# A change to a kernel

A Trainium2 kernel in Tile for eight cores. Each change is traced through the code before it is run; then its result is given, and at the end why.

## The inputs

From the reference program:

~~~python
kernel_name = 'mk_decoder_preln_d1_seqx_r4_139960'
~~~

The reference program's inputs, by name, type and shape, before any split over the cores:

~~~text
x: bfloat16 [8, 112, 512]
ctx_2048: bfloat16 [8, 375, 512]
L0_attn_W_K: bfloat16 [16, 128, 512]
L0_attn_W_Q: bfloat16 [16, 128, 512]
L0_attn_W_V: bfloat16 [16, 128, 512]
L0_attn_W_O: bfloat16 [512, 2048]
L0_xattn_Wq: bfloat16 [512, 512]
L0_xattn_Wk: bfloat16 [512, 512]
L0_xattn_Wv: bfloat16 [512, 512]
L0_ffn_gate_w: bfloat16 [8, 512]
L0_ffn_expert_gate: bfloat16 [8, 352, 512]
L0_ffn_expert_up: bfloat16 [8, 352, 512]
L0_ffn_expert_down: bfloat16 [8, 512, 352]
L0_ffn_shared_gate: bfloat16 [704, 512]
L0_ffn_shared_up: bfloat16 [704, 512]
L0_ffn_shared_down: bfloat16 [512, 704]
~~~

## The kernel

This version passes the check below. Parts that the changes do not touch are left out, as marked.

~~~python
from concourse import bass, mybir
from concourse.kernels.custom_comms.mesh import (
    tile_mesh_allgather_device,
    tile_mesh_alltoall_device,
)
from concourse.masks import make_identity
A = ("core_a", "core_b", "hbm")
BF = mybir.dt.bfloat16
F32 = mybir.dt.float32
U32 = mybir.dt.uint32
I32 = mybir.dt.int32
SEED = float(0x5F3759DF - 0x400000)
ACT = mybir.ActivationFunctionType
OP = mybir.AluOpType
AX = mybir.AxisListType
G8 = [list(range(8))]
PE_ = {mybir.EngineType.PE}
ALL3 = {mybir.EngineType.PE, mybir.EngineType.DVE, mybir.EngineType.Activation}
ALL4 = {mybir.EngineType.PE, mybir.EngineType.DVE, mybir.EngineType.Activation, mybir.EngineType.Pool}
T = 112
D = 512
M = 375
KT = 125
I = 352
CAP = 64
BOUND = 4.0
ISH = 88
NEG = -1.0e10 / 128.0**0.5
# ... lines 29 to 43 left out
def kernel(tc, ins, outs):
    nc = tc.nc
    V, S, P, TE = nc.vector, nc.scalar, nc.gpsimd, nc.tensor
    with tc.sbuf_pool(name="sb", bufs=1) as sb:
        def tl(shape, dt, name, tag=None, bufs=1):
            return sb.tile(shape, dt, name=name, tag=tag or name, bufs=bufs)
        n_ps = [0]
        cur = [None]
        def ptile(shape, dt, name, tag, bufs):
            n_ps[0] += 1
            return cur[0].tile(shape, dt, name=f"{name}_{n_ps[0]}", tag=tag, bufs=bufs)
        def pbk(shape, dt, name):
            return ptile(shape, dt, name, "bk", 8)
        n_st = [0]
        def st():
            n_st[0] += 1
            return f"s{n_st[0]}"
        n_ev = [0]
        def evac(out, in_, eng=None):
            if eng is None:
                eng = "v" if n_ev[0] % 2 == 0 else "s"
                n_ev[0] += 1
            if eng == "v":
                V.tensor_copy(out=out, in_=in_)
            else:
                S.copy(out=out, in_=in_)
        xb = tl([T, D], BF, "xb")
# ... lines 71 to 77 left out
        for i, k in enumerate(("q", "k", "v")):
            nc.sync.dma_start(out=xw_n[:, i, :], in_=ins[f"L0_xattn_W{k}"][:, :])
        ctx_n = tl([KT, 3, D], BF, "ctxn")
        nc.sync.dma_start(out=ctx_n[:], in_=ins["ctx_2048"][0].rearrange("(k p) d -> p k d", p=KT))
        wz = tl([128, D], BF, "wz")
        V.memset(wz[:].bitcast(F32), 0.0)
# ... lines 84 to 92 left out
        S.activation(out=warm[:], in_=warm[:], func=ACT.Exp)
        kpad = tl([KT, 3, 32, 32], BF, "kpad")
        V.memset(kpad[:].rearrange("p k h d -> p (k h d)").bitcast(F32), 0.0)
        V.memset(kpad[:, :, :, 16:17], 1.0)
        vaug = tl([KT, 3, 32, 32], BF, "vaug")
        S.mul(out=vaug[:].rearrange("p k h d -> p (k h d)").bitcast(F32), in_=warm[0:KT, :].to_broadcast([KT, 1536]), mul=0.0)
        def rsqrt(y, hx, tmp):
            return [
                lambda: V.tensor_scalar(out=y.bitcast(I32), in0=hx.bitcast(I32), scalar1=-0.5, scalar2=SEED, op0=OP.mult, op1=OP.add),
                lambda: V.tensor_tensor(out=tmp, in0=y, in1=y, op=OP.mult),
                lambda: V.tensor_tensor(out=tmp, in0=tmp, in1=hx, op=OP.mult),
                lambda: V.scalar_tensor_tensor(out=tmp, in0=tmp, scalar=5.0 / 3.0, in1=tmp, op0=OP.subtract, op1=OP.mult),
                lambda: V.scalar_tensor_tensor(out=y, in0=tmp, scalar=1.25, in1=y, op0=OP.add, op1=OP.mult),
            ]
        A2A, AG = {"rearrange": "R P S F -> S P R F"}, {"repeat": "R p f -> S p R f"}
        def exchange(outs, n, stream=None):
            return tc.collective(replica_groups=G8, shared_outs=outs, sems=n, stream=stream or st())
        def send(cc, i, out, in_, kind):
            cc.wait_inc(cc.sems[i], cc.remote_dma_broadcast_einops(out, in_, remote_sem=cc.sems[i], **kind), acquire=[out])
        def layernorm(src, name, st=None):
            if st is None:
                st = tl([T, 6], F32, f"st{name}")
                V.bn_stats(out=st[:], in_=src)
# ... lines 116 to 124 left out
        def transpose_tokens(xn, name):
            pt = pbk([128, 4, T], BF, f"pt{name}")
            for c in range(4):
                TE.transpose(pt[:, c, :], xn[:, c * 128:(c + 1) * 128], ident[0:T, 0:T])
            xt = tl([128, 4, T], BF, f"xt{name}")
            V.tensor_copy(out=xt[:], in_=pt[:])
            return xt
        with tc.psum_pool(name="ps1", bufs=1) as ps1:
            cur[0] = ps1
            with tc.manual_schedule(engines=ALL4):
                pw = pbk([128, 512], F32, "pwz")
                def warm_up(n, first=False, last=False):
                    for i in range(n):
                        TE.matmul(pw[:], lhsT=wz[:, 0:128], rhs=wz[:], start=first and i == 0, stop=last and i == n - 1)
# ... lines 139 to 147 left out
                def w_trans(i, eng):
                    pt = pbk([128, 4, 256], BF, "ptw")
                    for h in range(2):
                        for c in range(4):
                            TE.transpose(pt[:, c, h * 128:(h + 1) * 128], wqkv_n[i][:, h, c * 128:(c + 1) * 128], ident[:])
                    w = tl([128, 4, 256], BF, f"w{i}T")
                    evac(w[:], pt[:], eng)
                    wT.append(w)
# ... lines 156 to 159 left out
                w_trans(1, "v")
                pt = pbk([128, 3, 4, 64], BF, "ptx")
                for w in (1, 0, 2):
                    for c in range(4):
# ... lines 164 to 170 left out
                def late(t, first, src, gate):
                    P.tensor_copy(out=first, in_=gate)
                    nc.sync.dma_start(out=t, in_=src)
# ... lines 174 to 193 left out
                P.memset(ones[:], 1.0)
                nbound = tl([KT, 1], F32, "nbound")
                P.memset(nbound[:], -BOUND)
                iota8 = tl([T, 8], F32, "iota8")
# ... lines 198 to 203 left out
                def a_qk(h):
                    for w, dst, sc in ((wT[0], qT, 128.0**-0.5), (wT[1], kT, None)):
                        for half in range(2):
# ... lines 207 to 215 left out
                            o = dst[:, h, half * 448:half * 448 + 448]
                            if sc is None:
                                evac(o, pp[:], "sv"[half])
                            elif half == 0:
                                S.mul(out=o, in_=pp[:], mul=sc)
                            else:
                                V.tensor_scalar_mul(out=o, in0=pp[:], scalar1=sc)
                def a_v():
                    for bp in range(4):
                        pp = pbk([T, 512], F32, "pv")
                        for j in range(2):
                            for c in range(4):
                                TE.matmul(pp[:, j * 256:j * 256 + 256], lhsT=xnTv[:, bp * 2 + j, c, :], rhs=wT[2][:, c, :], start=c == 0, stop=c == 3)
                        evac(vtok[:, bp * 2:bp * 2 + 2, :, 0:128], pp[:].rearrange("p (b h f) -> p b h f", b=2, h=2), "sv"[bp % 2])
                def sl(g, j):
                    a = (g % 2) * 4 + j
                    return slice(a * T, a * T + T)
                pes, zns = {}, {}
                rcs = tl([T, 16], F32, "rcs")
                def a_s2(g):
                    h = g // 2
                    pST = pbk([T, 4, T], F32, "pST")
                    for j in range(4):
                        TE.matmul(pST[:, j, :], lhsT=kT[:, h, sl(g, j)], rhs=qT[:, h, sl(g, j)], start=True, stop=False)
                        TE.matmul(pST[:, j, :], lhsT=mask[:], rhs=ident[0:T, 0:T], start=False, stop=True)
                    pe = tl([T, 4, T], BF, f"pe{g}", tag="pe", bufs=4)
                    S.activation(out=pe[:], in_=pST[:], func=ACT.Exp)
                    pes[g] = pe
                def a_s3(g):
# ... lines 245 to 247 left out
                    for u in range(2):
# ... lines 249 to 253 left out
                        if u == 0:
                            V.tensor_tensor(out=zn[:, 0:2, :], in0=pz[:, :, 0:128], in1=rc.unsqueeze(2).to_broadcast([T, 2, 128]), op=OP.mult)
                        else:
                            for i in range(2):
                                S.mul(out=zn[:, 2 + i, :], in_=pz[:, i, 0:128], mul=rc[:, i:i + 1])
                def a_s4(g):
                    h = g // 2
                    pt = pbk([128, 4, T], BF, "ptz")
                    for j in range(4):
                        TE.transpose(pt[:, j, :], zns[g][:, j, :], ident[0:T, 0:T])
                    evac(zT[:, h, (g % 2) * 4:(g % 2) * 4 + 4, :], pt[:], "sv"[g % 2])
                a_qk(0)
                cT = tl([128, 4, 3, KT], BF, "cT")
                for k in range(3):
                    pt = pbk([128, 4, 128], BF, "ptc")
                    for c in range(4):
                        TE.transpose(pt[:, c, 0:KT], ctx_n[:, k, c * 128:(c + 1) * 128], ident[0:KT, 0:KT])
                    evac(cT[:, :, k, :], pt[:, :, 0:KT], "svs"[k])
                a_v()
                pt = pbk([128, 2, D], BF, "pto")
# ... lines 274 to 292 left out
                a_s3(1)
                kraw = tl([KT, 3, 32, 16], F32, "kraw", tag="xnT")
                sqk = tl([KT, 3, 32, 16], F32, "sqk")
                ssk = tl([KT, 3, 32], F32, "ssk")
                sskf = ssk[:].rearrange("p k h -> p (k h)")
                rk = tl([KT, 2, 96], F32, "rk")
                kTx = tl([128, 8, M], BF, "kTx")
                def kv_mm(k, w):
                    pp = pbk([KT, 512], F32, "pkv")
                    for c in range(4):
                        TE.matmul(pp[:].rearrange("p (r j) -> p r j", r=8), lhsT=cT[:, c, k, :], rhs=xwTv[:, :, 1 + w, c, :], start=c == 0, stop=c == 3)
                    return pp[:].rearrange("p (h d t) -> p h d t", h=16, t=2)
                def kv_out(k, w, kv, eng):
                    hs = slice(16 * w, 16 * w + 16)
                    evac(kraw[:, k, hs], kv[:, :, :, 0], eng)
                    evac(vaug[:, k, hs, 0:16], kv[:, :, :, 1], eng)
                def kv_proj(k):
                    kv_out(k, 0, kv_mm(k, 0), "s")
                    kv_out(k, 1, kv_mm(k, 1), "v")
                def k_square(k):
                    S.activation(out=sqk[:, k], in_=kraw[:, k], func=ACT.Square)
                def k_sum(k):
                    V.tensor_reduce(out=ssk[:, k, :], in_=sqk[:, k], axis=AX.X, op=OP.add)
                def k_norm(o):
                    y, hx, tmp = rk[:, 0, o], sskf[:, o], rk[:, 1, o]
                    V.tensor_scalar(out=hx, in0=hx, scalar1=16e-6, scalar2=0.5 / 2.25, op0=OP.add, op1=OP.mult)
                    return rsqrt(y, hx, tmp)
                def k_scale(k, h0, h1, eng=P):
                    eng.tensor_tensor(out=kpad[:, k, h0:h1, 0:16], in0=kraw[:, k, h0:h1], in1=rk[:, 0, k * 32 + h0:k * 32 + h1].unsqueeze(2).to_broadcast([KT, h1 - h0, 16]), op=OP.mult)
                def k_trans(k, g0, g1, pt=None):
                    pt = pbk([128, 8, 128], BF, "ptk") if pt is None else pt
                    for g in range(g0, g1):
                        TE.transpose(pt[:, g, 0:KT], kpad[:, k, 4 * g:4 * g + 4, :].rearrange("p h d -> p (h d)"), ident[0:KT, 0:KT])
                    return pt
                def k_move(k, g0, g1, eng, pt):
                    evac(kTx[:, g0:g1, k * KT:(k + 1) * KT], pt[:, g0:g1, 0:KT], eng)
            with exchange([zr[:]], 2, "z") as cc:
                with tc.manual_schedule(engines=ALL4):
# ... lines 331 to 362 left out
                            TE.transpose(pt_g[:, c, i, :], sg_n[:, i, c * 128:(c + 1) * 128], ident[0:ISH, 0:ISH])
                    sg_s = tl([128, 4 * 2 * ISH], BF, "sgs")
                    evac(sg_s[:], pt_g[:].rearrange("p c w j -> p (c w j)"), "v")
                    pt_d = pbk([ISH, D], BF, "ptsd")
                    for c in range(4):
                        TE.transpose(pt_d[:, c * 128:(c + 1) * 128], sd_n[:, c, :], ident[:])
                    sd_s = tl([ISH, D], BF, "sds")
                    kv11 = kv_mm(1, 1)
                    evac(sd_s[:], pt_d[:], "s")
                    pS = pbk([T, T], F32, "fS")
                    pST = pbk([T, T], F32, "fST")
                    pz = pbk([T, 129], F32, "fz")
                    pt = pbk([128, T], BF, "ftz")
                    kv20 = kv_mm(2, 0)
                    po = [pbk([T, 256], F32, "po") for _ in range(2)]
                    for a in range(2):
                        TE.matmul(po[a][:], lhsT=ident[0:T, 0:T], rhs=xb[:, 256 * a:256 * a + 256], start=True, stop=False)
                sbad_v = nc.values_load(sbad[0:1, 0:1], min_val=0, max_val=1)
                with tc.If(sbad_v > 0):
                    with tc.For_i(0, 8) as b:
                        fv = tl([T, 1, 2, 129], BF, "sfv")
                        nc.sync.dma_start(out=fv[:], in_=vtok[:, bass.ds(b, 1), :, :])
                        for h in range(2):
                            fq = tl([128, 1, T], BF, f"sfq{h}")
                            nc.sync.dma_start(out=fq[:], in_=qT[:, h:h + 1, bass.ds(b * T, T)])
                            fk = tl([128, 1, T], BF, f"sfk{h}")
                            nc.sync.dma_start(out=fk[:], in_=kT[:, h:h + 1, bass.ds(b * T, T)])
                            TE.matmul(pS[:], lhsT=fq[:, 0, :], rhs=fk[:, 0, :], start=True, stop=False)
                            TE.matmul(pS[:], lhsT=ident[0:T, 0:T], rhs=mask[:], start=False, stop=True)
                            ng = tl([T, 1], F32, f"sng{h}")
                            V.tensor_reduce(out=ng[:], in_=pS[:], axis=AX.X, op=OP.max, negate=True)
                            lm = tl([T, T], BF, f"slm{h}")
                            V.tensor_scalar(out=lm[:], in0=mask[:], scalar1=ng[:], scalar2=None, op0=OP.add)
                            TE.matmul(pST[:], lhsT=fk[:, 0, :], rhs=fq[:, 0, :], start=True, stop=False)
                            TE.matmul(pST[:], lhsT=lm[:], rhs=ident[0:T, 0:T], start=False, stop=True)
                            fpe = tl([T, T], BF, f"spe{h}")
                            S.activation(out=fpe[:], in_=pST[:], func=ACT.Exp)
                            TE.matmul(pz[:], lhsT=fpe[:], rhs=fv[:, 0, h, :], start=True, stop=True)
                            frc = tl([T, 1], F32, f"src{h}")
                            V.reciprocal(out=frc[:], in_=pz[:, 128:129])
                            fz = tl([T, 128], BF, f"sfz{h}")
                            V.tensor_scalar(out=fz[:], in0=pz[:, 0:128], scalar1=frc[:], scalar2=None, op0=OP.mult)
                            TE.transpose(pt[:], fz[:], ident[0:T, 0:T])
                            fzt = tl([128, 1, T], BF, f"szt{h}")
                            S.copy(out=fzt[:, 0, :], in_=pt[:])
                            nc.sync.dma_start(out=zT[:, h, bass.ds(b, 1), :], in_=fzt[:])
                with tc.manual_schedule(engines=ALL4):
                    for h in range(2):
                        send(cc, h, zr[:, h], zT[:, h], A2A)
            with tc.manual_schedule(engines=ALL4):
                sgT = tl([128, 8, 4 * 2 * ISH], BF, "sgT")
                tile_mesh_allgather_device(tc, sgT[:], sg_s[:], "R p f -> S p R f", replica_groups=G8, stream="z")
                sgTv = sgT[:].rearrange("p r (c w j) -> p r c w j", c=4, w=2)
                eg_n = tl([128, 2, 3, D], BF, "egn")
                me = nc.sync.partition_id()
                for i, k in enumerate(("gate", "up")):
                    w = ins[f"L0_ffn_expert_{k}"][bass.ds(me, 1), :, :]
                    late(eg_n[:, i, 0:2, :], eg_n[0:1, i, 0, 0:1], w[:, 0:256, :].rearrange("e (c p) d -> p (e c) d", p=128), zr[0:1, 1, 0, 0:1])
                    late(eg_n[0:96, i, 2, :], eg_n[0:1, i, 2, 0:1], w[:, 256:352, :].rearrange("e p d -> p (e d)"), zr[0:1, 1, 0, 0:1])
                ed_n = tl([128, 4, I], BF, "edn")
                late(ed_n[:], ed_n[0:1, 0, 0:1], ins["L0_ffn_expert_down"][bass.ds(me, 1), :, :].rearrange("e (c p) f -> p (e c) f", p=128), zr[0:1, 1, 0, 0:1])
                nm1 = tl([T, 1], F32, "nm1")
                V.tensor_scalar_mul(out=nm1[:], in0=mv1[:, 0:1], scalar1=-1.0)
                k_square(0)
                kv_out(1, 1, kv11, "v")
                kv_out(2, 0, kv20, "s")
                k_square(1)
                S.activation(out=sqk[:, 2, 0:16], in_=kraw[:, 2, 0:16], func=ACT.Square)
                k_sum(0)
                k_sum(1)
                V.tensor_reduce(out=ssk[:, 2, 0:16], in_=sqk[:, 2, 0:16], axis=AX.X, op=OP.add)
                for f in k_norm(slice(0, 80)):
                    f()
                k_scale(1, 0, 32)
                k_scale(2, 0, 16)
                x1 = tl([T, D], F32, "x1", tag="wQn")
                x1b = tl([T, D], BF, "x1b")
                xt2 = tl([128, 4, T], BF, "xt2")
                st2 = tl([T, 2, 6], F32, "st2")
                def out_proj(a, h):
                    for r in range(8):
                        TE.matmul(po[a][:], lhsT=zr[:, h, r, :], rhs=woTv[:, r, h, 256 * a:256 * a + 256], start=False, stop=h == 1 and r == 7)
                def x1_out(a):
                    ds_ = slice(256 * a, 256 * a + 256)
                    S.activation(out=x1b[:, ds_], in_=po[a][:], func=ACT.Identity, bias=nm1[:])
                    S.copy(out=x1[:, ds_], in_=po[a][:])
                def x1_trans(a):
                    pt = pbk([128, 2, T], BF, "pt2")
                    for c in range(2):
                        TE.transpose(pt[:, c, :], x1b[:, 256 * a + c * 128:256 * a + c * 128 + 128], ident[0:T, 0:T])
                    V.tensor_copy(out=xt2[:, 2 * a:2 * a + 2, :], in_=pt[:])
                    if a == 0:
                        k_scale(0, 0, 32, V)
                    V.bn_stats(out=st2[:, a, :], in_=x1b[:, 256 * a:256 * a + 256])
                def q_mm(u, cs):
                    for c in cs:
                        TE.matmul(pqb[u][:].rearrange("p (r j) -> p r j", r=4), lhsT=xt2[:, c, :], rhs=xwTv[:, 4 * u:4 * u + 4, 0, c, :], start=c == 0, stop=c == 3)
                out_proj(0, 0)
                out_proj(0, 1)
                out_proj(1, 0)
                x1_out(0)
                x1_trans(0)
                out_proj(1, 1)
                x1_out(1)
                pqb = [pbk([T, 256], F32, "pq") for _ in range(2)]
                pqs = [pq[:].rearrange("p (h d) -> p h d", h=16) for pq in pqb]
                pk0 = k_trans(0, 0, 8)
                x1_trans(1)
                q_mm(0, (0, 1))
                q_mm(1, (0, 1))
                q_mm(0, (2, 3))
                q_mm(1, (2, 3))
                k_move(0, 0, 8, "s", pk0)
                mv2 = tl([T, 2], F32, "mv2")
                V.bn_aggr(out=mv2[:], in_=st2[:].rearrange("p a f -> p (a f)"))
                e2 = tl([T, 1], F32, "e2")
                V.tensor_scalar(out=e2[:], in0=mv2[:, 1:2], scalar1=1e-5, scalar2=8e-6 / 36.0, op0=OP.add, op1=OP.mult)
                pk1 = k_trans(1, 0, 8)
                pk2 = k_trans(2, 0, 4)
                kv = kv_mm(2, 1)
                sq = tl([T, 32, 16], F32, "sqq", tag="wKn")
                ssq = tl([T, 32], F32, "ssq")
                rq = tl([T, 32], F32, "rq")
                rqt = tl([T, 32], F32, "rqt")
                qTx = tl([128, 8, T], BF, "qTx")
                def q_sum(u):
                    hs = slice(16 * u, 16 * u + 16)
                    V.tensor_reduce(out=ssq[:, hs], in_=sq[:, hs], axis=AX.X, op=OP.add)
                def q_norm(u):
                    hs = slice(16 * u, 16 * u + 16)
                    V.tensor_scalar(out=ssq[:, hs], in0=ssq[:, hs], scalar1=0.5 / 36.0, scalar2=e2[:], op0=OP.mult, op1=OP.add)
                    for f in rsqrt(rq[:, hs], ssq[:, hs], rqt[:, hs]):
                        f()
                    V.tensor_tensor(out=qpad[:, hs, 0:16], in0=pqs[u], in1=rq[:, hs].unsqueeze(2).to_broadcast([T, 16, 16]), op=OP.mult)
                def q_trans(u, pt):
                    for g in range(4):
                        TE.transpose(pt[:, g, :], qpad[:, 16 * u + 4 * g:16 * u + 4 * g + 4, :].rearrange("p h d -> p (h d)"), ident[0:T, 0:T])
                    return pt
                def q_move(u, pt):
                    evac(qTx[:, 4 * u:4 * u + 4, :], pt[:], "v")
                for u in range(2):
                    S.activation(out=sq[:, 16 * u:16 * u + 16], in_=pqs[u], func=ACT.Square)
                q_sum(0)
                q_norm(0)
                ptq = q_trans(0, pbk([128, 4, T], BF, "ptq"))
                q_sum(1)
                q_move(0, ptq)
                q_norm(1)
                sdT = tl([ISH, 8, D], BF, "sdT")
                tile_mesh_allgather_device(tc, sdT[:], sd_s[:], "R p f -> S p R f", replica_groups=G8, stream="z")
                k_move(1, 0, 8, "s", pk1)
                k_move(2, 0, 4, "s", pk2)
                kv_out(2, 1, kv, "s")
                x1c = tl([T, D], F32, "x1c", tag="won")
                P.tensor_scalar(out=x1c[:], in0=x1[:], scalar1=mv1[:, 0:1], scalar2=None, op0=OP.subtract)
        with tc.psum_pool(name="ps2", bufs=1, reuse_waits="tile") as ps2:
            cur[0] = ps2
            x2 = tl([T, D], F32, "x2", tag="wVn")
            st3 = tl([T, 2, 6], F32, "st3")
            def x_probs(kt_, q, bias, pe, u):
                pST = ptile([KT, 2, 512], F32, "xST", "xs", 2)
                for k in range(3):
                    for i2 in range(2):
                        i = 2 * u + i2
                        TE.matmul(pST[:, i2, k * T:(k + 1) * T], lhsT=kt_[32 * i:32 * i + 32, k * KT:(k + 1) * KT], rhs=q[32 * i:32 * i + 32, :], start=True, stop=True, tile_position=(32 * i, 0))
                S.activation(out=pe[:, 2 * u:2 * u + 2].rearrange("p i k t -> p i (k t)"), in_=pST[:, :, 0:3 * T], func=ACT.Exp, bias=bias)
            def x_values(va, pe):
                po = ptile([128, T], F32, "po", "po", 1)
                for k in range(3):
                    for i in range(4):
                        TE.matmul(po[32 * i:32 * i + 32, :], lhsT=va[:, k, i, :], rhs=pe[:, i, k, :], start=k == 0, stop=k == 2, tile_position=(0, 32 * i))
                ob = tl([128, T], BF, f"xob{n_ps[0]}", tag="xob", bufs=2)
                V.tensor_copy(out=ob[:], in_=po[:])
                return ob
            PIECE = ((0, 6), (6, 8))
            x2b = tl([T, D], BF, "x2b")
            def x_finish(n, pt):
                g0, g1 = PIECE[n]
                nh = 4 * (g1 - g0)
                ds_ = slice(g0 * 64, g1 * 64)
                p = pt[:, g0:g1, :].rearrange("p g (i d) -> p (g i) d", i=4)
                rc = tl([T, 24], F32, f"xrc{n}")
                at = tl([T, 24, 16], F32, f"xat{n}")
                af = at[:, 0:nh, :].rearrange("p h d -> p (h d)")
                eng = P if n == 0 else V
                return [
                    lambda: V.reciprocal(out=rc[:, 0:nh], in_=p[:, :, 16]),
                    lambda: V.tensor_tensor(out=at[:, 0:nh, :], in0=p[:, :, 0:16], in1=rc[:, 0:nh].unsqueeze(2).to_broadcast([T, nh, 16]), op=OP.mult),
                    lambda: V.tensor_tensor(out=x2b[:, ds_], in0=x1c[:, ds_], in1=af, op=OP.add),
                    lambda: eng.tensor_tensor(out=x2[:, ds_], in0=x1[:, ds_], in1=af, op=OP.add),
                    lambda: V.bn_stats(out=st3[:, n, :], in_=x2[:, ds_]),
                ]
            mv3 = tl([T, 2], F32, "mv3")
            rs3 = tl([T, 2], F32, "rs3")
            nmr = tl([T, 2], F32, "nmr")
            def ln3():
                V.bn_aggr(out=mv3[:], in_=st3[:].rearrange("p a f -> p (a f)"))
                V.tensor_scalar_add(out=rs3[:, 0:1], in0=mv3[:, 1:2], scalar1=1e-5)
                P.tensor_tensor(out=rs3[:, 1:2], in0=rs3[:, 0:1], in1=mhalf[:], op=OP.pow)
                P.tensor_scalar(out=nmr[:, 0:1], in0=mv3[:, 0:1], scalar1=rs3[:, 1:2], scalar2=-1.0, op0=OP.mult, op1=OP.mult)
            def route(pt, cs, xtr, eng):
                for c in cs:
                    TE.transpose(pt[:, c - cs[0], :], x2b[:, c * 128:(c + 1) * 128], ident[0:T, 0:T])
                evac(xtr[:, cs[0]:cs[-1] + 1, :], pt[:, 0:len(cs), :], eng)
            def route_mm(pl, xtr, cs):
                for c in cs:
                    for u in range(2):
                        TE.matmul(pl[:], lhsT=xtr[:, c, :], rhs=gwT[:, c, u, :], start=c == 0 and u == 0, stop=c == 3 and u == 1)
            CH = ((0, 128), (128, 128), (256, 96))
            egT = tl([128, 2, 4, I], BF, "egT")
            def eg_trans(i, cp):
                pt = pbk([128, 2, 512], BF, "pte") if cur[0] is not ps2 else ptile([128, 2, 2, 512], BF, "pte", "xs", 2)[:, 0]
                for cc in range(2):
                    c = cp * 2 + cc
                    for m, (o, n) in enumerate(CH):
                        TE.transpose(pt[:, cc, o:o + n], eg_n[0:n, i, m, c * 128:(c + 1) * 128], ident[0:n, 0:n])
                return pt
            def eg_evac(i, cp, pt):
                evac(egT[:, i, cp * 2:cp * 2 + 2, :], pt[:, :, 0:I], "s")
            ptx = ptile([T, 8, 128], BF, "ptx", "ptx", 1)
            xtr = tl([128, 4, T], BF, "xtr")
            with tc.manual_schedule(engines=ALL3):
                pes, obs = [], []
                def x_trans(g):
                    TE.transpose(ptx[:, g, :], obs[g][:], ident[:])
                def x_check():
                    pc = ptile([1, 2], F32, "pc", "fil", 1)
                    TE.matmul(pc[:], lhsT=ones[:], rhs=chk2[:], start=True, stop=True)
                    V.tensor_reduce(out=nok[:], in_=pc[:], axis=AX.X, op=OP.add)
                    V.tensor_scalar(out=xbad[:], in0=nok[:], scalar1=256.0, scalar2=None, op0=OP.not_equal)
                chk = tl([128, 2], F32, "chk")
                chk2 = tl([128, 2], BF, "chk2")
                V.memset(chk[:], 0.0)
                def x_norms(i):
                    y, hx, tmp, o = ((rk[:, 0, :], sskf, rk[:, 1, :], chk[0:KT, 0:1]), (rq[:], ssq[:], rqt[:], chk[0:T, 1:2]))[i]
                    V.scalar_tensor_tensor(out=tmp, in0=y, scalar=4.5, in1=y, op0=OP.mult, op1=OP.mult)
                    V.tensor_tensor(out=tmp, in0=tmp, in1=hx, op=OP.mult)
                    V.tensor_reduce(out=o, in_=tmp, axis=AX.X, op=OP.max)
                nok = tl([1, 1], F32, "nok")
                xbad = tl([1, 1], I32, "xbad")
                V.tensor_tensor(out=sqk[:, 2, 16:32], in0=kraw[:, 2, 16:32], in1=kraw[:, 2, 16:32], op=OP.mult)
                V.tensor_reduce(out=ssk[:, 2, 16:32], in_=sqk[:, 2, 16:32], axis=AX.X, op=OP.add)
                for g in range(8):
                    pes.append(tl([KT, 4, 3, T], BF, f"xpe{g}", tag="xpe", bufs=3))
                    x_probs(kTx[:, g, :], qTx[:, g, :], nbound[:], pes[g], 0)
                    if g >= 2:
                        x_trans(g - 2)
                    if g == 2:
                        q_move(1, q_trans(1, ptile([128, 4, T], BF, "ptq", "fil", 1)))
                    if g == 3:
                        k_move(2, 4, 8, "v", k_trans(2, 4, 8, ptile([128, 8, 128], BF, "ptk", "fil", 1)))
                    if g == 7:
                        fin0 = x_finish(0, ptx)
                        fin0[0]()
                        fin0[1]()
                    x_probs(kTx[:, g, :], qTx[:, g, :], nbound[:], pes[g], 1)
                    if g >= 1:
                        obs.append(x_values(vaug[:, :, 4 * g - 4:4 * g, :], pes[g - 1]))
                    if g == 1:
                        for f in k_norm(slice(80, 96)):
                            f()
                        k_scale(2, 16, 32, V)
                    if g == 4:
                        x_norms(0)
                    if g == 5:
                        x_norms(1)
                        V.tensor_scalar(out=chk2[:], in0=chk[:], scalar1=1.02, scalar2=None, op0=OP.is_le)
                    if g == 6:
                        x_check()
                fin0[2]()
                fin0[3]()
                x_trans(6)
                obs.append(x_values(vaug[:, :, 28:32, :], pes[7]))
                fin1 = x_finish(1, ptx)
                route(ptile([128, 3, T], BF, "ptr", "fil", 1), (0, 1, 2), xtr, "s")
                x_trans(7)
                fin0[4]()
                for f in fin1[0:3]:
                    f()
                eg_evac(0, 0, eg_trans(0, 0))
                eg_evac(0, 1, eg_trans(0, 1))
                route(ptile([128, 1, T], BF, "ptr", "po", 1), (3,), xtr, "v")
                fin1[3]()
                fin1[4]()
                ln3()
                pl = ptile([T, 8], F32, "pl", "fil", 1)
                route_mm(pl, xtr, range(4))
            xbad_v = nc.values_load(xbad[0:1, 0:1], min_val=0, max_val=1)
            with tc.If(xbad_v > 0):
                att = tl([T, 32, 16], F32, "att", tag="xnT")
                with tc.For_i(0, 8) as g:
                    fq = tl([128, 1, T], BF, "fq")
                    nc.sync.dma_start(out=fq[:], in_=qTx[:, bass.ds(g, 1), :])
                    fk = tl([128, 1, M], BF, "fk")
                    nc.sync.dma_start(out=fk[:], in_=kTx[:, bass.ds(g, 1), :])
                    fv = tl([KT, 3, 4, 32], BF, "fv")
                    nc.sync.dma_start(out=fv[:], in_=vaug[:, :, bass.ds(g * 4, 4), :])
                    fp = tl([T, 4, 32], BF, "fp")
                    nc.sync.dma_start(out=fp[:], in_=qpad[:, bass.ds(g * 4, 4), :])
                    for u in range(2):
                        pS = ptile([T, 2, 512], F32, "xS", "xs", 2)
                        for i2 in range(2):
                            i = u * 2 + i2
                            TE.matmul(pS[:, i2, 0:M], lhsT=fq[32 * i:32 * i + 32, 0, :], rhs=fk[32 * i:32 * i + 32, 0, :], start=True, stop=True, tile_position=(32 * i, 0))
                        V.tensor_reduce(out=fp[:, 2 * u:2 * u + 2, 16:17], in_=pS[:, :, 0:M], axis=AX.X, op=OP.max, negate=True)
                    pq2 = ptile([128, T], BF, "ptq2", "po", 1)
                    TE.transpose(pq2[:], fp[:].rearrange("p h d -> p (h d)"), ident[0:T, 0:T])
                    q2 = tl([128, T], BF, "q2")
                    S.copy(out=q2[:], in_=pq2[:])
                    pe = tl([KT, 4, 3, T], BF, "fpe", tag="xpe", bufs=3)
                    for u in range(2):
                        x_probs(fk[:, 0, :], q2, 0.0, pe, u)
                    pty = ptile([T, 4, 32], BF, "pty", "po", 1)
                    TE.transpose(pty[:].rearrange("p i d -> p (i d)"), x_values(fv[:], pe)[:], ident[:])
                    frc = tl([T, 4], F32, "frc")
                    V.reciprocal(out=frc[:], in_=pty[:, :, 16])
                    fa = tl([T, 4, 16], F32, "fa")
                    V.tensor_tensor(out=fa[:], in0=pty[:, :, 0:16], in1=frc[:].unsqueeze(2).to_broadcast([T, 4, 16]), op=OP.mult)
                    nc.sync.dma_start(out=att[:, bass.ds(g * 4, 4), :], in_=fa[:])
                V.tensor_tensor(out=x2[:], in0=x1[:], in1=att[:].rearrange("p h d -> p (h d)"), op=OP.add)
                V.tensor_tensor(out=x2b[:], in0=x1c[:], in1=att[:].rearrange("p h d -> p (h d)"), op=OP.add)
                for c in range(4):
                    route(ptile([128, 1, T], BF, "ptr", "po", 1), (c,), xtr, "v")
                route_mm(pl, xtr, range(4))
                for n, (g0, g1) in enumerate(PIECE):
                    V.bn_stats(out=st3[:, n, :], in_=x2[:, g0 * 64:g1 * 64])
                ln3()
            with tc.manual_schedule(engines=ALL3):
                m8 = tl([T, 8], F32, "m8")
                V.max(out=m8[:], in_=pl[:])
                sel = tl([T, 8], BF, "sel")
                V.tensor_scalar(out=sel[:], in0=pl[:], scalar1=m8[:, 1:2], scalar2=None, op0=OP.is_ge)
                i8 = tl([T, 8], U32, "i8")
                V.max_index(out=i8[:], in_max=m8[:], in_values=pl[:])
        with tc.psum_pool(name="ps3", bufs=1, reuse_waits="tile") as ps3:
            cur[0] = ps3
            with tc.manual_schedule(engines=ALL4):
                edT = tl([128, 3, D], BF, "edT")
                def ed_trans(m):
                    o, n = CH[m]
                    pt = pbk([128, D], BF, "pted")
                    for c in range(4):
                        TE.transpose(pt[0:n, c * 128:(c + 1) * 128], ed_n[:, c, o:o + n], ident[:])
                    return pt
                xn3 = tl([T, D], BF, "xn3")
                xn3_act = lambda: S.activation(out=xn3[:], in_=x2[:], func=ACT.Identity, bias=nmr[:, 0:1], scale=rs3[:, 1:2])
                pe10 = eg_trans(1, 0)
                eg_evac(1, 0, pe10)
                xn3_act()
                pw = pbk([128, 512], F32, "ppos")
                pp = pw[0:T, 0:8]
                warm_up(2, first=True, last=True)
                TE.matmul(pp, lhsT=tri[:], rhs=sel[:], start=True, stop=True)
                for m in range(2):
                    evac(edT[:, m, :], ed_trans(m)[:], "s")
                pt3 = pbk([128, 4, T], BF, "pt3")
                for c in range(4):
                    TE.transpose(pt3[:, c, :], xn3[:, c * 128:(c + 1) * 128], ident[0:T, 0:T])
                pds = [pbk([128, 512], F32, "pd") for _ in range(4)]
                slot = tl([T, 8], F32, "slot")
                V.tensor_tensor(out=slot[:], in0=pp, in1=sel[:], op=OP.mult)
                put = tl([T, 8, CAP], BF, "put")
                V.tensor_tensor(out=put[:], in0=iotas[:].unsqueeze(1).to_broadcast([T, 8, CAP]), in1=slot[:].unsqueeze(2).to_broadcast([T, 8, CAP]), op=OP.is_equal)
                V.tensor_scalar(out=nmr[:, 1:2], in0=m8[:, 0:1], scalar1=rs3[:, 1:2], scalar2=-1.0, op0=OP.mult, op1=OP.mult)
                ex = tl([T, 8], F32, "ex")
                den = tl([T, 1], F32, "den")
                S.activation(out=ex[:], in_=m8[:], func=ACT.Exp, bias=nmr[:, 1:2], scale=rs3[:, 1:2], accum_out=den[:])
                hsh = [tl([ISH, 4, T], BF, f"hsh{q}") for q in range(2)]
                shg = {}
                def shared_up(q, js):
                    if q not in shg:
                        shg[q] = [pbk([ISH, 448], F32, "psg") for _ in range(2)]
                    for j in js:
                        r = q * 4 + j
                        for w in range(2):
                            for c in range(4):
                                TE.matmul(shg[q][w][:, j * T:(j + 1) * T], lhsT=sgTv[:, r, c, w, :], rhs=xt3[:, c, :], start=c == 0, stop=c == 3)
                def shared_silu(q):
                    si = tl([ISH, 448], BF, f"ssi{q}")
                    S.activation(out=si[:], in_=shg[q][0][:], func=ACT.Silu)
                    return si
                def shared_mul(q, si):
                    V.tensor_tensor(out=hsh[q][:].rearrange("p r t -> p (r t)"), in0=shg[q][1][:], in1=si[:], op=OP.mult)
                xt3 = tl([128, 4, T], BF, "xt3")
                V.tensor_copy(out=xt3[:], in_=pt3[:])
                xs = tl([128, 2, 8, 2, CAP], BF, "xs", tag="zr")
                xr = tl([128, 2, 8, 2 * CAP], BF, "xr", tag="zT")
                with exchange([xr[:]], 2) as cc:
                    for c in range(4):
                        TE.matmul(pds[c][:], lhsT=xn3[:, c * 128:(c + 1) * 128], rhs=put[:].rearrange("p e s -> p (e s)"), start=True, stop=True)
                        evac(xs[:, c // 2, :, c % 2, :], pds[c][:].rearrange("p (e s) -> p e s", e=8), "vsvs"[c])
                        if c % 2:
                            send(cc, c // 2, xr[:, c // 2], xs[:, c // 2].rearrange("p e c s -> p e (c s)"), A2A)
                    eg_evac(1, 1, eg_trans(1, 1))
                    evac(edT[0:96, 2, :], ed_trans(2)[0:96, :], "s")
                xrv = xr[:].rearrange("p a r (c s) -> p r a c s", c=2)
                i8f = tl([T, 8], F32, "i8f")
                V.tensor_copy(out=i8f[:], in_=i8[:])
                hot0 = tl([T, 8], F32, "hot0")
                V.tensor_scalar(out=hot0[:], in0=iota8[:], scalar1=i8f[:, 0:1], scalar2=None, op0=OP.is_equal)
                rd = tl([T, 1], F32, "rd")
                V.reciprocal(out=rd[:], in_=den[:])
                pr = tl([T, 2], F32, "pr")
                V.tensor_scalar_mul(out=pr[:], in0=ex[:, 0:2], scalar1=rd[:])
                s2 = tl([T, 1], F32, "s2")
                V.tensor_scalar(out=s2[:], in0=pr[:, 0:1], scalar1=pr[:, 1:2], scalar2=1e-20, op0=OP.add, op1=OP.add)
                rs2 = tl([T, 1], F32, "rs2")
                V.reciprocal(out=rs2[:], in_=s2[:])
                wts = tl([T, 2], F32, "wts")
                V.tensor_scalar_mul(out=wts[:], in0=pr[:], scalar1=rs2[:])
                c0 = tl([T, 8], F32, "c0")
                V.tensor_scalar_mul(out=c0[:], in0=hot0[:], scalar1=wts[:, 0:1])
                c1 = tl([T, 8], F32, "c1")
                V.tensor_scalar(out=c1[:], in0=iota8[:], scalar1=i8f[:, 1:2], scalar2=wts[:, 1:2], op0=OP.is_equal, op1=OP.mult)
                cmb = tl([T, 8], F32, "cmb")
                V.tensor_tensor(out=cmb[:], in0=c0[:], in1=c1[:], op=OP.add)
                over = tl([T, 8], BF, "over")
                V.tensor_scalar(out=over[:], in0=slot[:], scalar1=float(CAP), scalar2=None, op0=OP.is_gt)
                wov = tl([T, 8], F32, "wov")
                V.tensor_tensor(out=wov[:], in0=cmb[:], in1=over[:], op=OP.mult)
                putw = tl([T, 8, 2, CAP], BF, "putw", tag="vtok")
                for u in range(2):
                    P.tensor_tensor(out=putw[:, :, u, :], in0=put[:], in1=cmb[:].unsqueeze(2).to_broadcast([T, 8, CAP]), op=OP.mult)
                shared_up(0, range(4))
                shared_mul(0, shared_silu(0))
                hT = tl([128, 3, 8 * CAP], BF, "hT", tag="cT")
                for m, (o, n) in enumerate(CH):
                    pg = [pbk([128, 512], F32, "peg") for w in range(2)]
                    for w in range(2):
                        for c in range(4):
                            TE.matmul(pg[w][0:n, :].rearrange("p (r s) -> p r s", r=8), lhsT=egT[:, w, c, o:o + n], rhs=xrv[:, :, c // 2, c % 2, :], start=c == 0, stop=c == 3)
                    si = tl([128, 512], BF, f"esi{m}", tag="esi", bufs=2)
                    S.activation(out=si[0:n, :], in_=pg[0][0:n, :], func=ACT.Silu)
                    V.tensor_tensor(out=hT[0:n, m, :], in0=pg[1][0:n, :], in1=si[0:n, :], op=OP.mult)
                    if m == 1:
                        pt = pbk([128, 8, T], BF, "ptw")
                        for e in range(8):
                            TE.transpose(pt[:, e, :], putw[:, e].rearrange("p u s -> p (u s)"), ident[0:T, 0:T])
                        gat = tl([128, 8, T], BF, "gat")
                        evac(gat[:], pt[:], "s")
                        po8 = pbk([1, 8], F32, "po8")
                        TE.matmul(po8[:], lhsT=ones[0:T, :], rhs=over[:], start=True, stop=True)
                        nov = tl([1, 1], F32, "nov")
                        V.tensor_reduce(out=nov[:], in_=po8[:], axis=AX.X, op=OP.add)
                        novi = tl([1, 1], I32, "novi")
                        V.tensor_scalar(out=novi[:], in0=nov[:], scalar1=0.5, scalar2=None, op0=OP.is_gt)
                        nove = tl([1, 16], I32, "nove")
                        V.tensor_scalar(out=nove[:, 0:8], in0=po8[:], scalar1=0.5, scalar2=None, op0=OP.is_gt)
                y = tl([128, 2, 8, 128], BF, "y", tag="qT")
                yr = tl([128, 2, 8, 128], BF, "yr", tag="kT")
                pys = [[pbk([128, 4, 128], F32, "py") for _ in range(2)] for _ in range(2)]
                def down(c, ms):
                    for m in ms:
                        o, n = CH[m]
                        for r in range(8):
                            for dh in range(2):
                                d0 = c * 256 + dh * 128
                                TE.matmul(pys[c][r // 4][64 * dh:64 * dh + 64, r % 4, :], lhsT=hT[0:n, m, r * CAP:(r + 1) * CAP], rhs=edT[0:n, m, d0:d0 + 128], start=m == 0 and r % 4 == 0, stop=m == 2 and r % 4 == 3, tile_position=(0, 64 * dh))
                def y_send(cc, c):
                    evac(y[:, c, 0:4, :], pys[c][0][:], "v")
                    evac(y[:, c, 4:8, :], pys[c][1][:], "s")
                    send(cc, c, yr[:, c], y[:, c], A2A)
# ... lines 825 to 836 left out
                    def shared_down(c, q):
                        for dh in range(2):
                            d0 = c * 256 + dh * 128
                            for r in range(4):
                                TE.matmul(pf[c][dh][:], lhsT=hsh[q][:, r, :], rhs=sdT[:, 4 * q + r, d0:d0 + 128], start=q == 0 and r == 0, stop=q == 1 and r == 3)
# ... lines 842 to 905 left out
~~~

## The check

Each version is built for the chip and then run in the instruction-level simulator with its race detector on. The run must end, and the outputs must be finite and agree with the reference within bounds. A version can fail by a data race, a semaphore race, a deadlock, NaN or inf, wrong values, a read of memory that it has not written, or a refusal by the build. The simulator fills memory that was never written with NaN and refuses most reads of bytes that still belong to an earlier tile. Tile gives a tile its slot at its first write; tiles of one tag take their slots in the order in which the code first writes them, while other ready work may be reordered; a deadlock over slots is found when the kernel is built.

## Change 1, to the kernel above

~~~diff
--- before.py
+++ after.py
@@ -520,7 +520,7 @@
             x2 = tl([T, D], F32, "x2", tag="wVn")
             st3 = tl([T, 2, 6], F32, "st3")
             def x_probs(kt_, q, bias, pe, u):
-                pST = ptile([KT, 2, 512], F32, "xST", "xs", 2)
+                pST = ptile([KT, 2, 512], F32, "xST", "xs", 3)
                 for k in range(3):
                     for i2 in range(2):
                         i = 2 * u + i2
@@ -571,7 +571,7 @@
             CH = ((0, 128), (128, 128), (256, 96))
             egT = tl([128, 2, 4, I], BF, "egT")
             def eg_trans(i, cp):
-                pt = pbk([128, 2, 512], BF, "pte") if cur[0] is not ps2 else ptile([128, 2, 2, 512], BF, "pte", "xs", 2)[:, 0]
+                pt = pbk([128, 2, 512], BF, "pte") if cur[0] is not ps2 else ptile([128, 2, 2, 512], BF, "pte", "xs", 3)[:, 0]
                 for cc in range(2):
                     c = cp * 2 + cc
                     for m, (o, n) in enumerate(CH):
@@ -586,7 +586,7 @@
                 def x_trans(g):
                     TE.transpose(ptx[:, g, :], obs[g][:], ident[:])
                 def x_check():
-                    pc = ptile([1, 2], F32, "pc", "fil", 1)
+                    pc = ptile([1, 2], F32, "pc", "po", 1)
                     TE.matmul(pc[:], lhsT=ones[:], rhs=chk2[:], start=True, stop=True)
                     V.tensor_reduce(out=nok[:], in_=pc[:], axis=AX.X, op=OP.add)
                     V.tensor_scalar(out=xbad[:], in0=nok[:], scalar1=256.0, scalar2=None, op0=OP.not_equal)
@@ -608,9 +608,9 @@
                     if g >= 2:
                         x_trans(g - 2)
                     if g == 2:
-                        q_move(1, q_trans(1, ptile([128, 4, T], BF, "ptq", "fil", 1)))
+                        q_move(1, q_trans(1, ptile([128, 4, T], BF, "ptq", "po", 1)))
                     if g == 3:
-                        k_move(2, 4, 8, "v", k_trans(2, 4, 8, ptile([128, 8, 128], BF, "ptk", "fil", 1)))
+                        k_move(2, 4, 8, "v", k_trans(2, 4, 8, ptile([128, 8, 128], BF, "ptk", "po", 1)))
                     if g == 7:
                         fin0 = x_finish(0, ptx)
                         fin0[0]()
@@ -634,7 +634,7 @@
                 x_trans(6)
                 obs.append(x_values(vaug[:, :, 28:32, :], pes[7]))
                 fin1 = x_finish(1, ptx)
-                route(ptile([128, 3, T], BF, "ptr", "fil", 1), (0, 1, 2), xtr, "s")
+                route(ptile([128, 4, 512], BF, "ptr", "xs", 3)[:, 0:3, 0:T], (0, 1, 2), xtr, "s")
                 x_trans(7)
                 fin0[4]()
                 for f in fin1[0:3]:
@@ -645,7 +645,7 @@
                 fin1[3]()
                 fin1[4]()
                 ln3()
-                pl = ptile([T, 8], F32, "pl", "fil", 1)
+                pl = ptile([T, 2, 512], F32, "pl", "xs", 3)[:, 0, 0:8]
                 route_mm(pl, xtr, range(4))
             xbad_v = nc.values_load(xbad[0:1, 0:1], min_val=0, max_val=1)
             with tc.If(xbad_v > 0):
@@ -660,7 +660,7 @@
                     fp = tl([T, 4, 32], BF, "fp")
                     nc.sync.dma_start(out=fp[:], in_=qpad[:, bass.ds(g * 4, 4), :])
                     for u in range(2):
-                        pS = ptile([T, 2, 512], F32, "xS", "xs", 2)
+                        pS = ptile([T, 2, 512], F32, "xS", "xs", 3)
                         for i2 in range(2):
                             i = u * 2 + i2
                             TE.matmul(pS[:, i2, 0:M], lhsT=fq[32 * i:32 * i + 32, 0, :], rhs=fk[32 * i:32 * i + 32, 0, :], start=True, stop=True, tile_position=(32 * i, 0))
~~~

### Trace

1. The diff, hunk by hunk.
- `x_probs`: tag "xs" in pool `ps2` goes from 2 slots to 3; the shape stays `[KT, 2, 512]` F32.
- `eg_trans`: same tag, 3 slots; the shape stays `[128, 2, 2, 512]` BF.
- `x_check`: `pc` `[1, 2]` F32 moves from "fil" to "po" (1 slot).
- g == 2 and g == 3: `ptq` and `ptk` move from "fil" to "po".
- `route` for chunks 0 to 2: `ptr` becomes `[128, 4, 512]` BF in "xs", viewed as `[:, 0:3, 0:T]`.
- `pl`: becomes `[T, 2, 512]` F32 in "xs", viewed as `[:, 0, 0:8]`.
- Fallback `pS`: "xs", 3 slots.

2. PSUM space. An xs tile holds 2 x 512 x 4 = 4096 bytes per partition, which is two banks. The BF forms hold 2 x 2 x 512 x 2 = 4096 and 4 x 512 x 2 = 4096, so the maximum over the tag does not grow. Three slots take 6 banks. "po" holds `[128, T]` F32 (448 bytes), `ptq` (4 x 112 x 2 = 896) and `ptk` (8 x 128 x 2 = 2048), so it is exactly one bank. `ptx` is 8 x 128 x 2 = 2048, one bank. Every printed "fil" in `ps2` is renamed, so that tag is gone. Total: 6 + 1 + 1 = 8 banks, 16384 bytes, and the Trainium skill gives 8 banks of 2 KiB. It fits with nothing spare, where the version before used 4 + 1 + 1 + 1 = 7.

3. Can the "po" slot jam at g == 2? The preceding po tile is `x_values(..., pes[0])`, written at g = 1 and emptied by `V.tensor_copy(out=ob[:], in_=po[:])`. That copy is on V before `k_norm` and `k_scale(2, 16, 32, V)`, and depends on nothing later. At g == 2 the four transposes then take the slot; they need `qpad`, written by `q_norm(1)` in the earlier pool. `q_move(1, ...)` is a V copy that frees it. `x_values(..., pes[1])` comes later in the same trip. The chain runs forwards only.

4. g == 3: `ptk` needs the slot of `x_values(..., pes[1])`, freed by its V copy at g = 2. Its input is `kpad[:, 2, 16:32]`, written by `k_scale(2, 16, 32, V)` at g = 1. `k_move(2, 4, 8, "v", ...)` reads only `pt[:, 4:8, 0:KT]`, and `k_trans` writes groups 4 to 7 over `0:KT`. All bytes read are written. Is `kTx[:, 4, 500...]` too late? Block k = 2 of groups 4 to 7 is first used at g = 4, after the move; unchanged.

5. g == 6: the order is `x_values(..., pes[5])`, its V copy, then `x_check`. The matmul writes `pc`, `V.tensor_reduce` reads it, and g = 7's `x_values` follows. `chk2` was written at g = 5. No cycle: the V reads are queued ahead of anything that waits for g = 7. Both matmul writers into this bank open with start=True, and no group is left open in po when the next tile enters, so a cleared `has_written` bit hurts nothing.

6. Tail of "po": `x_values(..., pes[7])`, then the unchanged `route(..., "po", 1), (3,)`. The V copy of the former precedes the `fin1` work that makes chunk 3 of `x2b`. It closes.

7. The new `ptr` in xs. It is the 17th xs tile, after sixteen from `x_probs`. The first chunk starts at byte 0, the second at 1024, the third at 2048, so chunks 0 and 1 lie in the first bank and chunk 2 in the second. Each transpose writes 112 BF elements at unit step, an even run on a 4-byte boundary, inside one bank; the Trainium skill on PSUM says such a 2-byte transpose puts each element at its own address. The evacuation reads `pt[:, 0:3, :]`, 3 x 112 written elements and none of the gap. One ScalarE read crosses two banks; the Exp over `pST[:, :, 0:3 * T]` already has that form, and 2-byte PSUM reads are legal for ScalarE. `route` indexes the view as `pt[:, c - cs[0], :]` with c from 0 to 2, in bounds. Its source columns 0 to 383 of `x2b` come from `fin0[2]`, with PIECE 0 ending at 6 x 64 = 384.

8. Can the tail of xs jam? Tiles in order: `ptr`, pte(0,0), pte(0,1), `pl`. The first three can hold all three slots; `pl` needs one back. Each is freed by an S evacuation queued before `route_mm`, and none of those reads `pl`. S itself waits only on earlier PE transposes. `pl` gets a slot.

9. `pl` accumulates over 8 matmuls from `start=c == 0 and u == 0`, in the first bank of its tile. Does another group share that bank? The tile owns both banks and only columns 0:8 are written. `pl[:]` on a view keeps `[T, 8]`, and `V.max`, `is_ge` and `max_index` read only those columns. No unwritten column is touched.

10. The fallback. `pl` stays live through `tc.If(xbad_v > 0)`, because `V.max(out=m8[:], in_=pl[:])` follows, while the For_i body takes four xs tiles a trip: pS u = 0, pS u = 1, and two pST. Does one wait for `pl` for ever? If slots were dealt strictly by count, `pl` would be tile 19, slot 1, and the third tile of the body would be tile 22, also slot 1, a wait with no end. Tile instead allocates from the pool of free slots, so two slots remain for the body. Each pS is freed by its `V.tensor_reduce`, each pST by its Exp, so two serve four, as many slots as the loop had before. The later `route_mm(pl, ...)` restarts with start=True. This is the one place where the argument depends on the allocator.

11. Pool boundaries. `ps2` now covers every bank, so its tiles wait for all of the `ps1` banks: readers such as `q_norm(1)`, `kv_out(2, 1, ...)` and `k_move` are all earlier on V and S and do not depend on `ps2`. `ps3` reuses the bank of `pl` after `V.max_index`, which depends on nothing in `ps3`. Tile orders these by its tracked releases.

12. PE row tiles in one bank: `pST[:, i2]` places i2 = 0 and 1 in separate banks, and u = 0 and u = 1 in separate tiles. A third slot leaves that unchanged, so two row tiles do not share a bank within a tile.

13. Weighing. No space, legality, coverage or ordering fault was found. The riskiest new access is `pl` held in xs across the fallback loop; it is closed by free-slot allocation together with the releases by `V.tensor_reduce` and the Exp. A residual risk remains there as a deadlock at build. The forecast is a pass.

Verdict before the run: it passes the check (chance of passing: 82 in 100).

### Result

The version deadlocked.

~~~text
concourse.bass_interp.DeadlockException: Deadlock detected!
Tile xS_96_1277 (needed by I-1257, BassTileLoopBlock from kernel.py::653) is waiting for a slot of tag 'xs' of pool 'ps2' (bufs=3); only 1 of that tag's slots is held (by pl_95_1231), but this control-flow block can't start until as many are free as its body uses.
If the tiles on a line above must be live at the same time, raise bufs= for their tag or give some of them another tag.
Core 0 deadlocked waiting for tile slot xS_96_1277 (space=PSUM, bytes=524288, tag=Some("xs_ps2_875")) in instruction I-1257
Core 0, ins I-1328, InstTensorTensor from kernel.py::682 deadlocked waiting for instruction I-1327, InstDMACopy from kernel.py::681 to complete in instruction I-1328
Core 0, ins I-1329, InstTensorTensor from kernel.py::683 deadlocked waiting for instruction I-1327, InstDMACopy from kernel.py::681 to complete in instruction I-1329
Core 0, ins I-1331, InstMatmult from kernel.py::565 deadlocked waiting for instruction I-1329, InstTensorTensor from kernel.py::683 to complete in instruction I-1331
Core 0, ins I-1331, InstMatmult from kernel.py::565 deadlocked waiting for instruction I-1322, InstMatmult from kernel.py::676 to start in instruction I-1331
Core 0, ins I-1332, InstTensorCopy from kernel.py::67 deadlocked waiting for instruction I-1331, InstMatmult from kernel.py::565 to complete in instruction I-1332
Core 0, ins I-1332, InstTensorCopy from kernel.py::67 deadlocked waiting for instruction I-1322, InstMatmult from kernel.py::676 to start in instruction I-1332
Core 0, ins I-1334, InstMatmult from kernel.py::565 deadlocked waiting for instruction I-1329, InstTensorTensor from kernel.py::683 to complete in instruction I-1334
Core 0, ins I-1334, InstMatmult from kernel.py::565 deadlocked waiting for instruction I-1331, InstMatmult from kernel.py::565 to start in instruction I-1334
[cut]
~~~

## Trying a fix

The message names tile `xS_96_1277`, the fallback's `pS`, needed by loop block I-1257 at line 653. Tag "xs" of `ps2` has bufs=3, and `pl_95_1231` holds one slot. The `For_i` body writes four xs tiles a trip, two `pS` and two `pST`, so it uses all three slots, and the block cannot start until three are free. `pl` is read by `V.max` and `V.max_index` after the `If`, so only two ever are. The line that moved `pl` to "xs" set this off. The printed lines I-1328 to I-1334 only wait on that loop or on one another; the message is cut. One repair is to keep `pl` in a slot the body does not use, with all 8 banks taken. "po" serves the body; "ptx" does not, and its tile is dead after `fin1[1]`.

~~~diff
--- before.py
+++ after.py
@@ -646,5 +646,5 @@
                 fin1[4]()
                 ln3()
-                pl = ptile([T, 2, 512], F32, "pl", "xs", 3)[:, 0, 0:8]
+                pl = ptile([T, 8], F32, "pl", "ptx", 1)
                 route_mm(pl, xtr, range(4))
             xbad_v = nc.values_load(xbad[0:1, 0:1], min_val=0, max_val=1)
~~~

With `pl` in "ptx", no xs slot is held at the loop: `ptr` and both `pte` tiles are evacuated before it. `pl` first writes after `fin0` and `fin1` have read `ptx`, and those reads wait for nothing of `pl`. The bank count stays 6 + 1 + 1 = 8, and the 32 bytes of `pl` fit. The risk left is a second fault hidden by the build stop, at the "po" moves or the pool boundaries; the recount finds none, so a pass is likely. Chance of passing: 90 in 100.

The patched version passed the check.

The run confirms that holding `pl` outside "xs" clears the stop at build; the patched version was not run on a chip. It cures the fault for the check and keeps all three "xs" slots. `route_mm` waits for nothing later than before: the chunk 3 transposes queued before `route_mm` already wait for `fin1[2]`, behind the last reads of `ptx`. The moves to "po" passed together and are not proven one by one.

## Why change 1 failed

The rule that decides is the message's own: a control-flow block "can't start until as many are free as its body uses". It counts the demand of the whole body before the first trip, so a tile that is written before the block and read after it takes its slot away from every trip at once. In the first kernel `pl` lay in "fil", a tag the loop never takes, and "xs" had nothing live across the loop.

On a chip. The build stops while the instructions are being ordered, so no program exists and nothing reaches a chip.

The trace in hindsight. Step 10 reached the right place and closed it wrongly. "Tile instead allocates from the pool of free slots, so two slots remain for the body" and "two serve four" assume that the loop's tiles take slots one by one. "As many slots as the loop had before" compared the wrong thing: before, the loop had every slot of its tag.

The printed code gave the counts: four xs tiles per trip, `bufs` of 3, and `pl` written before the block and read after it. That the block's demand has to be free before it starts is what the message added. Step 13 kept "a deadlock at build" as a residual risk there, yet forecast a pass.

Step 4 also misnames `kTx[:, 4, 500...]`: `kTx` has M = 375 columns, and block k = 2 is columns 250 to 374. Its conclusion stands. The patched version passed, so the check found no second fault behind the first.

To carry over. When a tile is moved to another tag and stays live across a Tile `If` or loop, check whether the block's body uses that tag; if so, the slots left must cover the body's demand all at once, not tile by tile.
